# A change to a kernel

A Trainium2 kernel in raw Bass. Each change is traced through the code before it is run; then its result is given, and at the end why.

## The inputs

From the reference program:

~~~python
kernel_name = 'mk_adaln_ffn_d1_seqx_r4_23ee62'
~~~

The reference program's inputs, by name, type and shape:

~~~text
x: float32 [2, 1024, 256]
cond_256: float32 [2, 64]
L0_cond_q_right: float32 [4, 64]
L0_cond_spectral_gate: float32 [1, 1, 1, 64]
L0_ffn_Wr: float32 [8, 256]
L0_ffn_W1: float32 [8, 256, 1024]
L0_ffn_b1: float32 [8, 1024]
L0_ffn_W2: float32 [8, 1024, 256]
L0_ffn_b2: float32 [8, 256]
~~~

## The kernel

This version passes the check below. Parts that the changes do not touch are left out, as marked.

~~~python
from contextlib import ExitStack
import numpy as np
import concourse.bass as bass
from concourse import mybir
F32 = mybir.dt.float32
F32R = mybir.dt.float32r
ALU = mybir.AluOpType
ACT = mybir.ActivationFunctionType
AX = mybir.AxisListType
P = 128
EPS = 1e-8
def rotation_terms():
    w, x, y, z = range(4)
    B = [[(w, 1), (x, 1), (y, 1), (z, 1)],
         [(x, -1), (w, 1), (z, -1), (y, 1)],
         [(y, -1), (z, 1), (w, 1), (x, -1)],
         [(z, -1), (y, -1), (x, 1), (w, 1)]]
    J = [[0, -1, -1, -1], [1, 0, -1, 1], [1, 1, 0, -1], [1, -1, 1, 0]]
    component = np.zeros((4, 4, 4), int)
    sign = np.zeros((4, 4, 4), np.float32)
    for o in range(4):
        for c in range(4):
# ... lines 23 to 26 left out
def adaln_ffn(nc, x, small, columns, W1_first, W1_second, W1_mid, W1_late, W1_last, W2, b2, out):
    n_batch, n_seq, C = x.shape
    CHUNK = 2 * P
    NE = W1_first.shape[2] - CHUNK
    F = 2 * CHUNK + W1_mid.shape[2] + W1_late.shape[2] + W1_last.shape[2]
    LANES = C // 4
    BLOCK = 512
    N_BLOCKS = n_batch * n_seq // BLOCK
    LAST = N_BLOCKS - 1
    TT = BLOCK // P
    SQ = 32
    QUADS = P // SQ
    KC = C // P
    FT = F // P
    SLOTS = 4
    LAG = 2
    SINGLE = 5
    N_QUAT = 4 + 16 + 1
    WARM_UP = 6
    PIECES = [(0, 2), (2, 4), (4, 5), (5, 6), (6, 8)]
    LATE_W1 = 3
    LAST_W1 = 4
    W2_TILES = 2
    assert C == KC * P == CHUNK and KC == 2 and FT == PIECES[-1][1]
    x_blocks = x.rearrange("a (b p j) c -> (a b) p j c", p=P, j=TT)
    x_squares = x.rearrange("a (b t n) (q c) -> (a b) q t n c", t=SQ, n=QUADS * TT, q=QUADS)
    SQUARES = QUADS * TT
    out_squares = out.rearrange("a (b t n) (q c) -> (a b) q t n c", t=SQ, n=SQUARES, q=QUADS)
    HALF = BLOCK // 2
# ... lines 56 to 59 left out
    with ExitStack() as ctx:
        def sb(name, shape, dt=F32):
            return ctx.enter_context(nc.sbuf_tensor(name, shape, dt))
        def sem(name):
            return ctx.enter_context(nc.semaphore(name))
        ident = sb("ident", [P, P])
        lane_eye = sb("lane_eye", [P, SQ])
        AT_SIGNS = KC * N_QUAT
# ... lines 68 to 83 left out
        column_M = sb("column_M", [P, KC, 4])
# ... lines 85 to 90 left out
        M = sb("M", [P, KC, 4])
        R = sb("R", [P, KC * 4, SQ])
        inv_both = sb("inv_both", [P, KC])
        scale = sb("scale", [P, KC])
        w1_first = sb("w1_first", [P, KC, CHUNK + NE])
        w1_second = sb("w1_second", [P, KC, CHUNK])
        w1_mid = sb("w1_mid", [P, KC, P])
        w1_late = sb("w1_late", [P, 4, KC, P])
        w1_late_sum = sb("w1_late_sum", [P, KC, P])
        w1_last = sb("w1_last", [P, 4, KC, CHUNK])
        w1_last_sum = sb("w1_last_sum", [P, KC, CHUNK])
        b2_all = sb("b2_all", [P, C])
        w2 = sb("w2", [P, FT, C])
        w1_hi = sb("w1_hi", [P, KC, F], F32R)
        w1_lo = sb("w1_lo", [P, KC, F], F32R)
        wr_wide = sb("wr_wide", [P, KC, SQ])
        w2_parts = sb("w2_parts", [P, FT, 2, C], F32R)
# ... lines 108 to 135 left out
        acc = [ctx.enter_context(nc.psum_tensor(f"acc{j}", [P, 512], F32)) for j in range(TT)]
# ... lines 137 to 139 left out
        pre = [ctx.enter_context(nc.psum_tensor(f"pre{i}", [P, 512], F32)) for i in range(3)]
        lT_bank = ctx.enter_context(nc.psum_tensor("lT_bank", [P, 512], F32))
        logitsT = lT_bank[:, :].rearrange("p (j t) -> p j t", j=N_BLOCKS * TT)
        xT_ps = [bank[:, 0:HALF] for bank in (acc[2], pre[2])]
        first_fold_banks = [bank[:, 0:CHUNK] for bank in acc[:KC]]
        wr_ps = [bank[:, CHUNK:CHUNK + NE] for bank in acc[:KC]]
        fold_banks = [None, acc[3][:, :].rearrange("p (k f) -> p k f", k=KC),
                      lT_bank[:, 0:KC * P].rearrange("p (k f) -> p k f", k=KC)]
        q_loaded = sem("q_loaded")
        first_x_loaded = sem("first_x_loaded")
        first_sq_loaded = [sem(f"first_sq_loaded{h}") for h in range(2)]
        w1_first_loaded = [sem(f"w1_first_loaded{k}") for k in range(KC)]
        w1_loaded = [None] + [sem(f"w1_loaded{i}") for i in range(1, len(PIECES))]
        columns_loaded = sem("columns_loaded")
        column_signed_ready = sem("column_signed_ready")
        column_terms_ready = sem("column_terms_ready")
        column_pairs_ready = sem("column_pairs_ready")
        column_M_ready = sem("column_M_ready")
        w1_late_added = sem("w1_late_added")
        w1_last_added = sem("w1_last_added")
        w2_loaded = [sem(f"w2_loaded{i}") for i in range(FT // W2_TILES)]
        b2_loaded = sem("b2_loaded")
        last_x_loaded = sem("last_x_loaded")
        x_sq_loaded = [None] + [sem(f"x_sq_loaded{b}") for b in range(1, N_BLOCKS)]
        prob_all_loaded = [sem(f"prob_all_loaded{b}") for b in range(LAST)]
# ... lines 165 to 181 left out
        folded = sem("folded")
# ... lines 183 to 185 left out
        w1_hi_ready = sem("w1_hi_ready")
        w1_lo_ready = sem("w1_lo_ready")
        w2_hi_ready = sem("w2_hi_ready")
# ... lines 189 to 195 left out
        first_xT_lo_ready = sem("first_xT_lo_ready")
# ... lines 197 to 205 left out
        pre_done = sem("pre_done")
# ... lines 207 to 217 left out
        block = ctx.enter_context(nc.Block())
        def chunk(i):
            return slice(PIECES[i][0] * P, PIECES[i][1] * P)
        def sums(b, k):
            return acc[KC * (b % 2) + k][:, :]
        def pre_bank(b, f):
            return pre[(FT * b + f) % len(pre)]
        def turned(b):
            return KC * (b + 1)
        def all_stored(b):
            return 16 * QUADS * (b + 2)
        def store(engine, j):
            engine.wait_ge(y_ready, j + 1)
            engine.dma_start(out_blocks[LAST, :, j, :], y[:, j, :]).then_inc(stored, 16)
        @block.sync
        def _(sp):
            sp.dma_start(quats[:, :], small).then_inc(q_loaded, 16)
            sp.dma_start(x_first[:, :, :], first_half).then_inc(first_x_loaded, 16)
            def load_first_squares(h):
                for q in range(QUADS):
                    sp.dma_start(x_sq[0][q * SQ:(q + 1) * SQ, h * SQUARES // 2:(h + 1) * SQUARES // 2, :],
                                 first_squares[h, q]).then_inc(first_sq_loaded[h], 16)
            def load_squares(b):
                for q in range(QUADS):
                    sp.dma_start(x_sq[b][q * SQ:(q + 1) * SQ, :, :], x_squares[b, q]).then_inc(x_sq_loaded[b], 16)
            def spread_prob(b):
                sp.wait_ge(prob_ready, b + 1)
                for q in range(QUADS):
                    rows = prob_all[b][q * SQ:(q + 1) * SQ, :]
                    if b == 0:
                        for h in range(2):
                            sp.dma_start(rows[:, h * SQUARES // 2:(h + 1) * SQUARES // 2],
                                         prob[b][:, h * TT // 2:(h + 1) * TT // 2]).then_inc(prob_all_loaded[b], 16)
                    else:
                        sp.dma_start(rows, prob[b][:, :]).then_inc(prob_all_loaded[b], 16)
            load_first_squares(1)
            sp.dma_start(w1_mid[:, :, :], W1_mid).then_inc(w1_loaded[2], 16)
            def load_w2(i):
                tiles = slice(i * W2_TILES, (i + 1) * W2_TILES)
                sp.dma_start(w2[:, tiles, :], W2[i]).then_inc(w2_loaded[i], 16)
            def load_components(piece, source, loaded):
                by_component = source.rearrange("(o l) k f -> l o (k f)", o=4)
                for q in range(QUADS):
                    sp.dma_start(piece[q * SQ:(q + 1) * SQ, :, :, :].rearrange("l o k f -> l o (k f)"),
                                 by_component).then_inc(loaded, 16)
            sp.dma_start(column_quats[:, :], columns).then_inc(columns_loaded, 16)
            load_w2(0)
            load_components(w1_late, W1_late, w1_loaded[LATE_W1])
            load_w2(1)
            load_components(w1_last, W1_last, w1_loaded[LAST_W1])
            load_w2(2)
            load_squares(1)
            load_w2(3)
            load_first_squares(0)
            sp.dma_start(b2_all[:, :], b2.to_broadcast([P, C])).then_inc(b2_loaded, 16)
            load_squares(2)
            load_squares(3)
            sp.dma_start(x_last[:, :, :], x_blocks[LAST]).then_inc(last_x_loaded, 16)
            spread_prob(0)
            for b in range(LAST):
                if b + 1 < LAST:
                    spread_prob(b + 1)
                sp.wait_ge(out_ready, b + 1)
                for q in range(QUADS):
                    rows = out_sq[q * SQ:(q + 1) * SQ, :, :]
# ... lines 283 to 286 left out
                    else:
                        sp.dma_start(out_squares[b, q], rows).then_inc(stored, 16)
            for j in range(0, TT, 2):
                store(sp, j)
            sp.wait_ge(stored, all_stored(LAST - 1) + 16 * TT)
        @block.gpsimd
        def _(pool):
# ... lines 294 to 319 left out
            nc.gpsimd.tensor_tensor(column_M[:, :, :], column_pairs[:, :, :, 0], column_pairs[:, :, :, 1],
                                    ALU.add).then_inc(column_M_ready, 1)
            pool.wait_ge(max_ready, 1)
            nc.gpsimd.tensor_tensor(shifted[:, :, :], logits,
                                    logit_max[:, :].unsqueeze(2).to_broadcast([P, N_BLOCKS * TT, NE]),
                                    ALU.subtract).then_inc(shifted_ready, 1)
            pool.wait_ge(shifted_ready, 1)
            for b in range(N_BLOCKS):
# ... lines 328 to 330 left out
        def _(act):
            act.wait_ge(warm_zeroed, 1)
            for k in range(KC):
                act.dma_start(w1_first[:, k, :], W1_first[k]).then_inc(w1_first_loaded[k], 16)
            act.dma_start(w1_second[:, :, :], W1_second).then_inc(w1_loaded[1], 16)
            nc.scalar.activation(gelu_scratch[:, :], warm[:, :], ACT.Gelu)
            def split_x(b, k):
                act.wait_ge(x_turned, turned(b - 1) + k + 1)
                nc.scalar.activation(xT_hi[b % 2][:, k, :], xT[b][:, k, :], ACT.Copy,
                                     scale=scale[:, k:k + 1]).then_inc(xT_hi_ready, 1)
            def first_x_high(half, k):
                tokens = slice(half * HALF, (half + 1) * HALF)
                if half == 0:
                    act.wait_ge(first_x_turned, k + 1)
                    source = xT_ps[k]
                else:
                    act.wait_ge(x_turned, k + 1)
                    source = xT[0][:, k, tokens]
                nc.scalar.activation(xT_hi[0][:, k, tokens], source, ACT.Copy,
                                     scale=scale[:, k:k + 1]).then_inc(first_xT_hi_ready, 1)
            def copy_first_x():
                for k in range(KC):
                    act.wait_ge(first_xT_lo_ready, k + 1)
                    nc.scalar.activation(xT[0][:, k, 0:HALF], xT_ps[k], ACT.Copy).then_inc(xT_copied, 1)
            def first_w1_high(k):
                act.wait_ge(folded, k + 1)
                nc.scalar.activation(w1_hi[:, k, chunk(0)], first_fold_banks[k], ACT.Copy
                                     ).then_inc(w1_first_hi_ready, 1)
            def split_w1(i):
                act.wait_ge(folded, KC * (i + 1))
                nc.scalar.activation(w1_hi[:, :, chunk(i)], fold_banks[i], ACT.Copy).then_inc(w1_hi_ready, 1)
            def late_w1_high():
                act.wait_ge(w1_late_added, 4 * KC)
                nc.scalar.activation(w1_hi[:, :, chunk(LATE_W1)], w1_late_sum[:, :, :], ACT.Copy
                                     ).then_inc(w1_hi_ready, 1)
            def last_w1_high():
                act.wait_ge(w1_last_added, 4 * KC)
                nc.scalar.activation(w1_hi[:, :, chunk(LAST_W1)], w1_last_sum[:, :, :], ACT.Copy).then_inc(w1_hi_ready, 1)
            def gelu(b, f):
                act.wait_ge(pre_done, FT * b + f + 1)
                if f >= SLOTS:
                    act.wait_ge(acc_done, (FT - 1) * b + f + 1 - SLOTS)
                elif b > 0 and f == SLOTS - 1:
                    act.wait_ge(tile_done, TT * b)
                elif b > 0:
                    act.wait_ge(acc_done, (FT - 1) * (b - 1) + FT + f + 1 - SLOTS)
                s = f % SLOTS
                nc.scalar.activation(h_hi[:, s, :], pre_bank(b, f)[:, :], ACT.Gelu,
                                     bias=b1_cols[:, f:f + 1]).then_inc(h_hi_ready, 1)
                nc.scalar.activation(h_all[:, s, :], pre_bank(b, f)[:, :], ACT.Gelu,
                                     bias=b1_cols[:, f:f + 1]).then_inc(h_ready, 1)
            def add_bias(b):
                act.wait_ge(tile_done, TT * (b + 1))
                if b > 0:
                    act.wait_ge(y_turned, KC * b)
                for k in range(KC):
                    nc.scalar.activation(yT[:, k, :], sums(b, k), ACT.Identity, bias=b2_cols[:, k:k + 1]
                                         ).then_inc(yT_ready, 1)
            for k in range(KC):
                first_w1_high(k)
            act.wait_ge(scale_ready, 1)
            for k in range(KC):
                first_x_high(0, k)
            split_w1(1)
            for k in range(KC):
                first_x_high(1, k)
            copy_first_x()
            for b in range(N_BLOCKS):
                for f in range(FT):
                    gelu(b, f)
                    if b > 0 and f == 0:
                        add_bias(b - 1)
                    if b == 0 and f == 0:
                        split_w1(2)
                    if b == 0 and f == 1:
                        late_w1_high()
                    if b == 0 and f == 4:
                        last_w1_high()
                    if f == (5 if b == 0 else 4) and b < LAST:
                        for k in range(KC):
                            split_x(b + 1, k)
            for j in range(1, TT, 2):
                store(act, j)
        @block.vector
        def _(dve):
# ... lines 416 to 418 left out
            nc.vector.tensor_reduce(lane_eye[:, :], ident[:, :].rearrange("p (o l) -> p l o", l=SQ),
                                    AX.X, ALU.add).then_inc(lane_eye_ready, 1)
            def terms_of(k):
                dve.wait_ge(signed_ready, 1)
                nc.vector.tensor_tensor(terms[:, 4 * k:4 * k + 4, :],
                                        signed[:, k, :].rearrange("p (c t) -> p c t", t=4),
                                        left_terms[:, k, :].unsqueeze(1).to_broadcast([P, 4, 4]),
                                        ALU.mult).then_inc(terms_ready, 1)
            def sums_of(k):
                dve.wait_ge(terms_ready, k + 1)
                nc.vector.tensor_reduce(M[:, k, :], terms[:, 4 * k:4 * k + 4, :], AX.X, ALU.add).then_inc(M_ready, 1)
            def rotation(k):
                dve.wait_ge(M_ready, k + 1)
                nc.vector.tensor_tensor(R[:, 4 * k:4 * k + 4, :], lane_eye[:, :].unsqueeze(1).to_broadcast([P, 4, SQ]),
                                        M[:, k, :].unsqueeze(2).to_broadcast([P, 4, SQ]), ALU.mult).then_inc(R_ready, 1)
            dve.wait_ge(q_loaded, 16)
            nc.vector.tensor_tensor(signed[:, :, :], right_terms, signs.unsqueeze(1).to_broadcast([P, KC, 16]),
                                    ALU.mult).then_inc(signed_ready, 1)
            dve.wait_ge(eps_set, 1)
            nc.vector.tensor_tensor(squares[:, :, 0:2], left_terms[:, :, 0:2], left_terms[:, :, 0:2],
                                    ALU.mult).then_inc(squares_ready, 1)
            terms_of(0)
            nc.vector.tensor_tensor(squares[:, :, 3:7], right_terms[:, :, ::4], right_terms[:, :, ::4],
                                    ALU.mult).then_inc(squares_ready, 1)
            sums_of(0)
            terms_of(1)
            dve.wait_ge(lane_eye_ready, 1)
            rotation(0)
            dve.wait_ge(squares_ready, 2)
            nc.vector.tensor_reduce(norms[:, 0, :], squares[:, :, 0:3], AX.X, ALU.add).then_inc(norms_ready, 1)
            sums_of(1)
            nc.vector.tensor_reduce(norms[:, 1, :], squares[:, :, 3:8], AX.X, ALU.add).then_inc(norms_ready, 1)
            rotation(1)
            dve.wait_ge(inv_norms_ready, 1)
            nc.vector.tensor_tensor(inv_both[:, :], inv_norms[:, 0, :], inv_norms[:, 1, :],
                                    ALU.mult).then_inc(inv_both_ready, 1)
            dve.wait_ge(inv_both_ready, 1)
            nc.vector.tensor_tensor(scale[:, :], inv_both[:, :], gate.rearrange("p k o -> p (k o)"),
                                    ALU.mult).then_inc(scale_ready, 1)
            dve.wait_ge(scale_ready, 1)
            def split_x(b, k):
                dve.wait_ge(xT_hi_ready, KC * (b - 1) + k + 1)
                nc.vector.scalar_tensor_tensor(
                    out=xT_lo[b % 2][:, k, :], in0=xT[b][:, k, :], scalar=scale[:, k:k + 1],
                    in1=xT_hi[b % 2][:, k, :].bitcast(F32), op0=ALU.mult, op1=ALU.subtract).then_inc(xT_lo_ready, 1)
            def first_x_low(half):
                tokens = slice(half * HALF, (half + 1) * HALF)
                for k in range(KC):
                    dve.wait_ge(first_xT_hi_ready, KC * half + k + 1)
                    nc.vector.scalar_tensor_tensor(
                        out=xT_lo[0][:, k, tokens], in0=xT_ps[k] if half == 0 else xT[0][:, k, tokens],
                        scalar=scale[:, k:k + 1], in1=xT_hi[0][:, k, tokens].bitcast(F32), op0=ALU.mult,
                        op1=ALU.subtract).then_inc(first_xT_lo_ready, 1)
            def turn_first_x():
                dve.wait_ge(first_sq_loaded[1], 16 * QUADS)
                for k in range(KC):
                    nc.vector.transpose(
                        xT[0][:, k, HALF:BLOCK].rearrange("p (j t s) -> p j s t", j=TT // 2, s=QUADS),
                        x_sq[0][:, SQUARES // 2:SQUARES, k::KC].rearrange("p (s j) c -> p j s c", j=TT // 2)
                        ).then_inc(x_turned, 1)
            def first_w1_low(k):
                dve.wait_ge(w1_first_hi_ready, k + 1)
                nc.vector.tensor_tensor(w1_lo[:, k, chunk(0)], first_fold_banks[k],
                                        w1_hi[:, k, chunk(0)].bitcast(F32), ALU.subtract).then_inc(w1_first_lo_ready, 1)
            def take_router(k):
                nc.vector.tensor_scalar(wr_wide[:, k, 0:NE], wr_ps[k], scale[:, k:k + 1], None,
                                        ALU.mult).then_inc(wr_ready, 1)
            def split_w1(i):
                dve.wait_ge(w1_hi_ready, i)
                nc.vector.tensor_tensor(w1_lo[:, :, chunk(i)], fold_banks[i], w1_hi[:, :, chunk(i)].bitcast(F32),
                                        ALU.subtract).then_inc(w1_lo_ready, 1)
            def add_components(piece, total, half, added):
                for o in (0, 1) if half == 0 else (2, 3):
                    for k in range(KC):
                        if o == 0:
                            nc.vector.tensor_scalar(total[:, k, :], piece[:, 0, k, :], column_M[:, k, 0:1], None,
                                                    ALU.mult).then_inc(added, 1)
                        else:
                            dve.wait_ge(added, KC * (o - 1) + k + 1)
                            nc.vector.scalar_tensor_tensor(
                                out=total[:, k, :], in0=piece[:, o, k, :], scalar=column_M[:, k, o:o + 1],
                                in1=total[:, k, :], op0=ALU.mult, op1=ALU.add).then_inc(added, 1)
            def sum_late_w1(half):
                if half == 0:
                    dve.wait_ge(column_M_ready, 1)
                    dve.wait_ge(w1_loaded[LATE_W1], 16 * QUADS)
                add_components(w1_late, w1_late_sum, half, w1_late_added)
            def sum_last_w1(half):
                if half == 0:
                    dve.wait_ge(w1_loaded[LAST_W1], 16 * QUADS)
                add_components(w1_last, w1_last_sum, half, w1_last_added)
            def late_w1_low():
                dve.wait_ge(w1_hi_ready, LATE_W1)
                nc.vector.tensor_tensor(w1_lo[:, :, chunk(LATE_W1)], w1_late_sum[:, :, :],
                                        w1_hi[:, :, chunk(LATE_W1)].bitcast(F32), ALU.subtract).then_inc(w1_lo_ready, 1)
            def last_w1_low():
                dve.wait_ge(w1_hi_ready, LAST_W1)
                nc.vector.tensor_tensor(w1_lo[:, :, chunk(LAST_W1)], w1_last_sum[:, :, :],
                                        w1_hi[:, :, chunk(LAST_W1)].bitcast(F32), ALU.subtract).then_inc(w1_lo_ready, 1)
            def split_w2(i):
                tiles = slice(i * W2_TILES, (i + 1) * W2_TILES)
                dve.wait_ge(w2_loaded[i], 16)
                nc.vector.tensor_copy(w2_parts[:, tiles, 0, :], w2[:, tiles, :]).then_inc(w2_hi_ready, 1)
                dve.wait_ge(w2_hi_ready, i + 1)
                nc.vector.tensor_tensor(w2_parts[:, tiles, 1, :], w2[:, tiles, :],
                                        w2_parts[:, tiles, 0, :].bitcast(F32), ALU.subtract).then_inc(w2_lo_ready, 1)
            def turn_x(b):
                dve.wait_ge(x_sq_loaded[b], 16 * QUADS)
                for k in range(KC):
                    nc.vector.transpose(xT[b][:, k, :].rearrange("p (j t s) -> p j s t", j=TT, s=QUADS),
                                        x_sq[b][:, :, k::KC].rearrange("p (s j) c -> p j s c", j=TT)
                                        ).then_inc(x_turned, 1)
            def low_hidden(b, f):
                s = f % SLOTS
                dve.wait_ge(h_ready, FT * b + f + 1)
                nc.vector.tensor_tensor(h_lo[:, s, :], h_all[:, s, :], h_hi[:, s, :].bitcast(F32),
                                        ALU.subtract).then_inc(h_lo_ready, 1)
            def all_logits():
                dve.wait_ge(logitsT_done, 1)
                nc.vector.transpose(logits_wide[:, :, :], logitsT).then_inc(logits_turned, 1)
                dve.wait_ge(logits_turned, 1)
                nc.vector.tensor_reduce(logit_max[:, :], logits, AX.X, ALU.max).then_inc(max_ready, 1)
            def probability(b):
                dve.wait_ge(exps_ready, b + 1)
                nc.vector.tensor_reduce(exp_sum[:, :], exps[b][:, :, :], AX.X, ALU.add).then_inc(sum_ready, 1)
                dve.wait_ge(sum_ready, b + 1)
                nc.vector.reciprocal(inv_sum[:, :], exp_sum[:, :]).then_inc(inv_sum_ready, 1)
                dve.wait_ge(inv_sum_ready, b + 1)
                nc.vector.tensor_tensor(prob[b][:, :], exps[b][:, :, NE - 1], inv_sum[:, :], ALU.mult).then_inc(prob_ready, 1)
                dve.wait_ge(prob_ready, b + 1)
            def turn_sums(b, k):
                dve.wait_ge(yT_ready, KC * b + k + 1)
                if b > 1:
                    dve.wait_ge(weighed_ready, b - 1)
                n_parts = 2 if b == 0 else 1
                j = TT // n_parts
                for h in range(n_parts):
                    tokens = slice(h * BLOCK // n_parts, (h + 1) * BLOCK // n_parts)
                    rows = slice(h * SQUARES // n_parts, (h + 1) * SQUARES // n_parts)
                    last = nc.vector.transpose(y_sq[b % 2][:, rows, k::KC].rearrange("p (s j) c -> p j s c", j=j),
                                               yT[:, k, tokens].rearrange("p (j t s) -> p j s t", j=j, s=QUADS))
                last.then_inc(y_turned, 1)
            def weigh(b):
                dve.wait_ge(prob_all_loaded[b], 16 * QUADS * (2 if b == 0 else 1))
                dve.wait_ge(y_turned, KC * (b + 1))
                if b > 0:
                    dve.wait_ge(out_ready, b)
                nc.vector.tensor_tensor(weighed[:, :, :], y_sq[b % 2][:, :, :],
                                        prob_all[b][:, :].unsqueeze(2).to_broadcast([P, SQUARES, LANES]),
                                        ALU.mult).then_inc(weighed_ready, 1)
            def add_x(b):
                if b == 0:
                    for h in range(2):
                        dve.wait_ge(first_sq_loaded[h], 16 * QUADS)
                else:
                    dve.wait_ge(x_sq_loaded[b], 16 * QUADS)
                    dve.wait_ge(stored, all_stored(b - 1))
                dve.wait_ge(weighed_ready, b + 1)
                nc.vector.tensor_tensor(out_sq[:, :, :], weighed[:, :, :], x_sq[b][:, :, :], ALU.add).then_inc(out_ready, 1)
            def bias_and_x(j):
                dve.wait_ge(b2_loaded, 16)
                dve.wait_ge(last_x_loaded, 16)
                nc.vector.scalar_tensor_tensor(
                    out=rest[:, j, :], in0=b2_all[:, :], scalar=prob[LAST][:, j:j + 1], in1=x_last[:, j, :],
                    op0=ALU.mult, op1=ALU.add).then_inc(rest_ready, 1)
            def add_low(j):
                nc.vector.scalar_tensor_tensor(
                    out=part[:, j, :].rearrange("t (p k) -> t p k", k=KC), in0=by_channel[1][j],
                    scalar=prob[LAST][:, j:j + 1], in1=rest[:, j, :].rearrange("t (p k) -> t p k", k=KC),
                    op0=ALU.mult, op1=ALU.add).then_inc(part_ready, 1)
            def add_high(j):
                nc.vector.scalar_tensor_tensor(
                    out=y[:, j, :].rearrange("t (p k) -> t p k", k=KC), in0=by_channel[0][j],
                    scalar=prob[LAST][:, j:j + 1], in1=part[:, j, :].rearrange("t (p k) -> t p k", k=KC),
                    op0=ALU.mult, op1=ALU.add).then_inc(y_ready, 1)
            def last_lows():
                dve.wait_ge(acc_done, (FT - 1) * LAST + SINGLE)
                dve.wait_ge(rest_ready, TT)
                for j in range(TT):
                    add_low(j)
            def finish_last():
                dve.wait_ge(part_ready, TT)
                for j in range(TT):
                    dve.wait_ge(tile_done, TT * LAST + j + 1)
                    add_high(j)
            for k in range(KC):
                first_w1_low(k)
            turn_first_x()
            first_x_low(0)
            first_x_low(1)
            split_w1(1)
            dve.wait_ge(wr_padded, 1)
            for k in range(KC):
                take_router(k)
            split_w2(0)
            sum_late_w1(0)
            for b in range(N_BLOCKS):
                low_hidden(b, 0)
                if b == 0:
                    sum_late_w1(1)
                    split_w1(2)
                else:
                    turn_sums(b - 1, 0)
                if b == 2:
                    probability(0)
                low_hidden(b, 1)
                if b == 0:
                    split_w2(1)
                    late_w1_low()
                else:
                    turn_sums(b - 1, 1)
                if b == 2:
                    probability(1)
                low_hidden(b, 2)
                if b == 0:
                    sum_last_w1(0)
                if b == 1:
                    turn_x(2)
                if b == 2:
                    weigh(0)
                if b == LAST:
                    weigh(2)
                low_hidden(b, 3)
                if b == 0:
                    sum_last_w1(1)
                    split_w2(2)
                if b == 1:
                    turn_x(LAST)
                if b == 2:
                    add_x(0)
                if b == LAST:
# ... lines 650 to 681 left out
        def _(pe):
# ... lines 683 to 685 left out
            def first_fold():
                for k in range(KC):
                    pe.wait_ge(w1_first_loaded[k], 16)
                    pe.wait_ge(R_ready, k + 1)
                    nc.tensor.matmul(acc[k][:, 0:CHUNK + NE], R[:, 4 * k:4 * k + 4, :], w1_first[:, k, :],
                                     start=True, stop=True).then_inc(folded, 1)
            def turn_first_x():
                channels = x_first[:, :, :].rearrange("p j (m k) -> p j k m", k=KC)
                pe.wait_ge(ident_ready, 1)
                pe.wait_ge(first_x_loaded, 16)
                for k in range(KC):
                    for j in range(TT // 2):
                        last = nc.tensor.transpose(xT_ps[k][:, j * P:(j + 1) * P], channels[:, j, k], ident[:, :])
                    last.then_inc(first_x_turned, 1)
            def fold(i):
                pe.wait_ge(w1_loaded[i], 16)
                piece = [None, w1_second, w1_mid][i]
                for k in range(KC):
                    nc.tensor.matmul(fold_banks[i][:, k, :], R[:, 4 * k:4 * k + 4, :], piece[:, k, :],
                                     start=True, stop=True).then_inc(folded, 1)
            def router():
                pe.wait_ge(wr_ready, KC)
                pe.wait_ge(xT_copied, KC)
                pe.wait_ge(w1_lo_ready, 2)
                pe.wait_ge(x_turned, turned(LAST))
                for i in range(N_BLOCKS):
                    tokens = xT[i][:, :, :].rearrange("p k (j s t) -> p k s j t", j=TT, s=QUADS)
                    for k in range(KC):
                        for s in range(QUADS):
                            last = nc.tensor.matmul(lT_bank[s * SQ:(s + 1) * SQ, i * P:(i + 1) * P], wr_wide[:, k, :],
                                                    tokens[:, k, s, :, :], start=(k == 0), stop=(k == KC - 1),
                                                    tile_position=(0, s * SQ))
                last.then_inc(logitsT_done, 1)
            def opening():
                def products(w, part_of_x, half, f, ends=False):
                    tokens = slice(half * HALF, (half + 1) * HALF)
                    for k in range(KC):
                        last = nc.tensor.matmul(pre_bank(0, f)[:, tokens], w[:, k, f * P:(f + 1) * P], part_of_x[0][:, k, tokens],
                                                start=(w is w1_hi and part_of_x is xT_hi and half == 0 and k == 0),
                                                stop=(ends and k == KC - 1), skip_group_check=True)
                    return last
                pe.wait_ge(w1_first_hi_ready, KC)
                for half in range(2):
                    pe.wait_ge(first_xT_hi_ready, KC * (half + 1))
                    for f in range(2):
                        products(w1_hi, xT_hi, half, f)
                    if half == 0:
                        pe.wait_ge(w1_first_lo_ready, KC)
                    for f in range(2):
                        products(w1_lo, xT_hi, half, f)
                    if half == 0:
                        fold(2)
                for f in range(2):
                    for half in range(2):
                        pe.wait_ge(first_xT_lo_ready, KC * (half + 1))
                        last = products(w1_hi, xT_lo, half, f, ends=(half == 1))
                    last.then_inc(pre_done, 1)
            def first_product(b, f):
                if b == 0:
                    pe.wait_ge(w1_lo_ready, max(i for i, (first, _) in enumerate(PIECES) if first <= f))
                if b == 0 and f == 2:
                    pe.wait_ge(xT_copied, KC)
                else:
                    pe.wait_ge(h_ready, FT * b + f + 1 - len(pre))
                bank = pre_bank(b, f)
                cols = slice(f * P, (f + 1) * P)
                hi, lo = xT_hi[b % 2], xT_lo[b % 2]
                steps = [(w1_hi, hi, 0), (w1_hi, lo, 0), (w1_hi, hi, 1), (w1_hi, lo, 1), (w1_lo, hi, 0), (w1_lo, hi, 1)]
                for n, (w, part_of_x, k) in enumerate(steps):
                    last = nc.tensor.matmul(bank[:, :], w[:, k, cols], part_of_x[:, k, :],
                                            start=(n == 0), stop=(n == len(steps) - 1))
                last.then_inc(pre_done, 1)
            def turned_product(b, f):
                s = f % SLOTS
                if b == 0 and f % W2_TILES == 0:
                    pe.wait_ge(w2_lo_ready, f // W2_TILES + 1)
                if f == 0 and b == 0:
                    pe.wait_ge(w1_first_lo_ready, KC)
                    pe.wait_ge(wr_ready, KC)
                if f == 0 and b == 1:
                    pe.wait_ge(xT_copied, KC)
                    pe.wait_ge(w1_lo_ready, 1)
                if f == 0 and b > 1:
                    pe.wait_ge(yT_ready, KC * (b - 1))
# ... lines 770 to 775 left out
                for k in range(KC):
                    last = nc.tensor.matmul(sums(b, k), w2_parts[:, f, 0, k * P:(k + 1) * P], h_lo[:, s, :],
                                            start=False, stop=(f == FT - 1))
                    if f == FT - 1:
                        last.then_inc(tile_done, TT // KC)
                if f < FT - 1:
                    last.then_inc(acc_done, 1)
            def high(f, j):
                rows = h_hi[:, f % SLOTS, j * P:(j + 1) * P]
                if f < SINGLE:
                    nc.tensor.matmul(acc[j][:, :], rows, w2_parts[:, f, :, :], start=(f == 0), stop=False)
                else:
                    nc.tensor.matmul(acc_high[j], rows, w2_parts[:, f, 0, :], start=False, stop=False,
                                     skip_group_check=True)
                    nc.tensor.matmul(acc_high[j], rows, w2_parts[:, f, 1, :], start=False, stop=False,
                                     skip_group_check=True)
            def low(f, j):
                return nc.tensor.matmul(acc_high[j], h_lo[:, f % SLOTS, j * P:(j + 1) * P], w2_parts[:, f, 0, :],
                                        start=False, stop=(f in (SINGLE - 1, FT - 1)), skip_group_check=(f >= SINGLE))
            def second_product(f):
                pe.wait_ge(h_hi_ready, FT * LAST + f + 1)
                for j in range(TT):
                    if f == 0:
                        pe.wait_ge(yT_ready, KC * LAST if j // KC == (LAST - 1) % 2 else KC * (LAST - 1))
                    if f == SINGLE:
                        pe.wait_ge(part_ready, j + 1)
                    high(f, j)
                pe.wait_ge(h_lo_ready, FT * LAST + f + 1)
                for j in range(TT):
                    last = low(f, j)
                last.then_inc(acc_done, 1)
            def last_two():
                f = FT - 1
# ... lines 809 to 816 left out
                low(f - 1, TT - 1)
                for j in range(1, TT):
                    high(f, j)
                    low(f, j).then_inc(tile_done, 1)
            first_fold()
            turn_first_x()
            fold(1)
            opening()
            for b in range(N_BLOCKS):
                for f in range(FT):
                    if b > 0 or f > 1:
                        first_product(b, f)
                    if b > 0 and f == 0:
# ... lines 830 to 843 left out
def kernel(**inputs):
# ... lines 845 to 878 left out
    args = [nc.dram_tensor(f"in_{name}", a.shape, mybir.dt.from_np(a.dtype), kind="ExternalInput").ap()
            for name, a in arrays.items()]
    out = nc.dram_tensor("out", arrays["x"].shape, F32, kind="ExternalOutput").ap()
# ... lines 882 to 885 left out
~~~

## The check

Each version is built for the chip and then run in the instruction-level simulator with its race detector on. The run must end, and the outputs must be finite and agree with the reference within bounds. A version can fail by a data race, a semaphore race, a deadlock, NaN or inf, wrong values, a read of memory that it has not written, or a refusal by the build. The simulator fills memory that was never written with NaN and refuses most reads of bytes that still belong to an earlier tile.

## Change 1, to the kernel above

~~~diff
--- before.py
+++ after.py
@@ -44,6 +44,7 @@
     N_QUAT = 4 + 16 + 1
     WARM_UP = 6
     PIECES = [(0, 2), (2, 4), (4, 5), (5, 6), (6, 8)]
+    MID_W1 = 2
     LATE_W1 = 3
     LAST_W1 = 4
     W2_TILES = 2
@@ -94,7 +95,8 @@
         scale = sb("scale", [P, KC])
         w1_first = sb("w1_first", [P, KC, CHUNK + NE])
         w1_second = sb("w1_second", [P, KC, CHUNK])
-        w1_mid = sb("w1_mid", [P, KC, P])
+        w1_mid = sb("w1_mid", [P, 4, KC, P])
+        w1_mid_sum = sb("w1_mid_sum", [P, KC, P])
         w1_late = sb("w1_late", [P, 4, KC, P])
         w1_late_sum = sb("w1_late_sum", [P, KC, P])
         w1_last = sb("w1_last", [P, 4, KC, CHUNK])
@@ -143,8 +145,7 @@
         xT_ps = [bank[:, 0:HALF] for bank in (acc[2], pre[2])]
         first_fold_banks = [bank[:, 0:CHUNK] for bank in acc[:KC]]
         wr_ps = [bank[:, CHUNK:CHUNK + NE] for bank in acc[:KC]]
-        fold_banks = [None, acc[3][:, :].rearrange("p (k f) -> p k f", k=KC),
-                      lT_bank[:, 0:KC * P].rearrange("p (k f) -> p k f", k=KC)]
+        fold_bank = acc[3][:, :].rearrange("p (k f) -> p k f", k=KC)
         q_loaded = sem("q_loaded")
         first_x_loaded = sem("first_x_loaded")
         first_sq_loaded = [sem(f"first_sq_loaded{h}") for h in range(2)]
@@ -155,6 +156,7 @@
         column_terms_ready = sem("column_terms_ready")
         column_pairs_ready = sem("column_pairs_ready")
         column_M_ready = sem("column_M_ready")
+        w1_mid_added = sem("w1_mid_added")
         w1_late_added = sem("w1_late_added")
         w1_last_added = sem("w1_last_added")
         w2_loaded = [sem(f"w2_loaded{i}") for i in range(FT // W2_TILES)]
@@ -251,7 +253,6 @@
                     else:
                         sp.dma_start(rows, prob[b][:, :]).then_inc(prob_all_loaded[b], 16)
             load_first_squares(1)
-            sp.dma_start(w1_mid[:, :, :], W1_mid).then_inc(w1_loaded[2], 16)
             def load_w2(i):
                 tiles = slice(i * W2_TILES, (i + 1) * W2_TILES)
                 sp.dma_start(w2[:, tiles, :], W2[i]).then_inc(w2_loaded[i], 16)
@@ -260,8 +261,9 @@
                 for q in range(QUADS):
                     sp.dma_start(piece[q * SQ:(q + 1) * SQ, :, :, :].rearrange("l o k f -> l o (k f)"),
                                  by_component).then_inc(loaded, 16)
+            load_w2(0)
             sp.dma_start(column_quats[:, :], columns).then_inc(columns_loaded, 16)
-            load_w2(0)
+            load_components(w1_mid, W1_mid, w1_loaded[MID_W1])
             load_components(w1_late, W1_late, w1_loaded[LATE_W1])
             load_w2(1)
             load_components(w1_last, W1_last, w1_loaded[LAST_W1])
@@ -356,9 +358,23 @@
                 act.wait_ge(folded, k + 1)
                 nc.scalar.activation(w1_hi[:, k, chunk(0)], first_fold_banks[k], ACT.Copy
                                      ).then_inc(w1_first_hi_ready, 1)
-            def split_w1(i):
-                act.wait_ge(folded, KC * (i + 1))
-                nc.scalar.activation(w1_hi[:, :, chunk(i)], fold_banks[i], ACT.Copy).then_inc(w1_hi_ready, 1)
+            def second_w1_high():
+                act.wait_ge(folded, KC * 2)
+                nc.scalar.activation(w1_hi[:, :, chunk(1)], fold_bank, ACT.Copy).then_inc(w1_hi_ready, 1)
+            def first_component(i, piece, total, added):
+                act.wait_ge(column_M_ready, 1)
+                act.wait_ge(w1_loaded[i], 16 * QUADS)
+                for k in range(KC):
+                    nc.scalar.activation(total[:, k, :], piece[:, 0, k, :], ACT.Copy,
+                                         scale=column_M[:, k, 0:1]).then_inc(added, 1)
+            def w2_high(i):
+                tiles = slice(i * W2_TILES, (i + 1) * W2_TILES)
+                act.wait_ge(w2_loaded[i], 16)
+                nc.scalar.activation(w2_parts[:, tiles, 0, :], w2[:, tiles, :], ACT.Copy).then_inc(w2_hi_ready, 1)
+            def mid_w1_high():
+                act.wait_ge(w1_mid_added, 4 * KC)
+                nc.scalar.activation(w1_hi[:, :, chunk(MID_W1)], w1_mid_sum[:, :, :], ACT.Copy
+                                     ).then_inc(w1_hi_ready, 1)
             def late_w1_high():
                 act.wait_ge(w1_late_added, 4 * KC)
                 nc.scalar.activation(w1_hi[:, :, chunk(LATE_W1)], w1_late_sum[:, :, :], ACT.Copy
@@ -391,21 +407,29 @@
             act.wait_ge(scale_ready, 1)
             for k in range(KC):
                 first_x_high(0, k)
-            split_w1(1)
+            second_w1_high()
             for k in range(KC):
                 first_x_high(1, k)
             copy_first_x()
+            w2_high(0)
+            first_component(MID_W1, w1_mid, w1_mid_sum, w1_mid_added)
             for b in range(N_BLOCKS):
                 for f in range(FT):
                     gelu(b, f)
                     if b > 0 and f == 0:
                         add_bias(b - 1)
-                    if b == 0 and f == 0:
-                        split_w1(2)
                     if b == 0 and f == 1:
+                        mid_w1_high()
+                        first_component(LATE_W1, w1_late, w1_late_sum, w1_late_added)
+                        w2_high(1)
+                    if b == 0 and f == 2:
                         late_w1_high()
-                    if b == 0 and f == 4:
+                    if b == 0 and f == 3:
+                        first_component(LAST_W1, w1_last, w1_last_sum, w1_last_added)
+                        w2_high(2)
                         last_w1_high()
+                    if b == 0 and f == 6:
+                        w2_high(3)
                     if f == (5 if b == 0 else 4) and b < LAST:
                         for k in range(KC):
                             split_x(b + 1, k)
@@ -483,30 +507,34 @@
             def take_router(k):
                 nc.vector.tensor_scalar(wr_wide[:, k, 0:NE], wr_ps[k], scale[:, k:k + 1], None,
                                         ALU.mult).then_inc(wr_ready, 1)
-            def split_w1(i):
-                dve.wait_ge(w1_hi_ready, i)
-                nc.vector.tensor_tensor(w1_lo[:, :, chunk(i)], fold_banks[i], w1_hi[:, :, chunk(i)].bitcast(F32),
+            def second_w1_low():
+                dve.wait_ge(w1_hi_ready, 1)
+                nc.vector.tensor_tensor(w1_lo[:, :, chunk(1)], fold_bank, w1_hi[:, :, chunk(1)].bitcast(F32),
                                         ALU.subtract).then_inc(w1_lo_ready, 1)
             def add_components(piece, total, half, added):
-                for o in (0, 1) if half == 0 else (2, 3):
+                for o in (1,) if half == 0 else (2, 3):
                     for k in range(KC):
-                        if o == 0:
-                            nc.vector.tensor_scalar(total[:, k, :], piece[:, 0, k, :], column_M[:, k, 0:1], None,
-                                                    ALU.mult).then_inc(added, 1)
-                        else:
-                            dve.wait_ge(added, KC * (o - 1) + k + 1)
-                            nc.vector.scalar_tensor_tensor(
-                                out=total[:, k, :], in0=piece[:, o, k, :], scalar=column_M[:, k, o:o + 1],
-                                in1=total[:, k, :], op0=ALU.mult, op1=ALU.add).then_inc(added, 1)
+                        dve.wait_ge(added, KC * (o - 1) + k + 1)
+                        nc.vector.scalar_tensor_tensor(
+                            out=total[:, k, :], in0=piece[:, o, k, :], scalar=column_M[:, k, o:o + 1],
+                            in1=total[:, k, :], op0=ALU.mult, op1=ALU.add).then_inc(added, 1)
+            def sum_mid_w1(half):
+                if half == 0:
+                    dve.wait_ge(column_M_ready, 1)
+                    dve.wait_ge(w1_loaded[MID_W1], 16 * QUADS)
+                add_components(w1_mid, w1_mid_sum, half, w1_mid_added)
             def sum_late_w1(half):
                 if half == 0:
-                    dve.wait_ge(column_M_ready, 1)
                     dve.wait_ge(w1_loaded[LATE_W1], 16 * QUADS)
                 add_components(w1_late, w1_late_sum, half, w1_late_added)
             def sum_last_w1(half):
                 if half == 0:
                     dve.wait_ge(w1_loaded[LAST_W1], 16 * QUADS)
                 add_components(w1_last, w1_last_sum, half, w1_last_added)
+            def mid_w1_low():
+                dve.wait_ge(w1_hi_ready, MID_W1)
+                nc.vector.tensor_tensor(w1_lo[:, :, chunk(MID_W1)], w1_mid_sum[:, :, :],
+                                        w1_hi[:, :, chunk(MID_W1)].bitcast(F32), ALU.subtract).then_inc(w1_lo_ready, 1)
             def late_w1_low():
                 dve.wait_ge(w1_hi_ready, LATE_W1)
                 nc.vector.tensor_tensor(w1_lo[:, :, chunk(LATE_W1)], w1_late_sum[:, :, :],
@@ -518,7 +546,6 @@
             def split_w2(i):
                 tiles = slice(i * W2_TILES, (i + 1) * W2_TILES)
                 dve.wait_ge(w2_loaded[i], 16)
-                nc.vector.tensor_copy(w2_parts[:, tiles, 0, :], w2[:, tiles, :]).then_inc(w2_hi_ready, 1)
                 dve.wait_ge(w2_hi_ready, i + 1)
                 nc.vector.tensor_tensor(w2_parts[:, tiles, 1, :], w2[:, tiles, :],
                                         w2_parts[:, tiles, 0, :].bitcast(F32), ALU.subtract).then_inc(w2_lo_ready, 1)
@@ -606,32 +633,32 @@
             turn_first_x()
             first_x_low(0)
             first_x_low(1)
-            split_w1(1)
+            second_w1_low()
             dve.wait_ge(wr_padded, 1)
             for k in range(KC):
                 take_router(k)
             split_w2(0)
-            sum_late_w1(0)
+            sum_mid_w1(0)
             for b in range(N_BLOCKS):
                 low_hidden(b, 0)
                 if b == 0:
-                    sum_late_w1(1)
-                    split_w1(2)
+                    sum_mid_w1(1)
                 else:
                     turn_sums(b - 1, 0)
                 if b == 2:
                     probability(0)
                 low_hidden(b, 1)
                 if b == 0:
+                    mid_w1_low()
+                    sum_late_w1(0)
                     split_w2(1)
-                    late_w1_low()
                 else:
                     turn_sums(b - 1, 1)
                 if b == 2:
                     probability(1)
                 low_hidden(b, 2)
                 if b == 0:
-                    sum_last_w1(0)
+                    sum_late_w1(1)
                 if b == 1:
                     turn_x(2)
                 if b == 2:
@@ -640,6 +667,8 @@
                     weigh(2)
                 low_hidden(b, 3)
                 if b == 0:
+                    late_w1_low()
+                    sum_last_w1(0)
                     sum_last_w1(1)
                     split_w2(2)
                 if b == 1:
@@ -697,16 +726,14 @@
                     for j in range(TT // 2):
                         last = nc.tensor.transpose(xT_ps[k][:, j * P:(j + 1) * P], channels[:, j, k], ident[:, :])
                     last.then_inc(first_x_turned, 1)
-            def fold(i):
-                pe.wait_ge(w1_loaded[i], 16)
-                piece = [None, w1_second, w1_mid][i]
-                for k in range(KC):
-                    nc.tensor.matmul(fold_banks[i][:, k, :], R[:, 4 * k:4 * k + 4, :], piece[:, k, :],
+            def second_fold():
+                pe.wait_ge(w1_loaded[1], 16)
+                for k in range(KC):
+                    nc.tensor.matmul(fold_bank[:, k, :], R[:, 4 * k:4 * k + 4, :], w1_second[:, k, :],
                                      start=True, stop=True).then_inc(folded, 1)
             def router():
                 pe.wait_ge(wr_ready, KC)
                 pe.wait_ge(xT_copied, KC)
-                pe.wait_ge(w1_lo_ready, 2)
                 pe.wait_ge(x_turned, turned(LAST))
                 for i in range(N_BLOCKS):
                     tokens = xT[i][:, :, :].rearrange("p k (j s t) -> p k s j t", j=TT, s=QUADS)
@@ -733,13 +760,11 @@
                         pe.wait_ge(w1_first_lo_ready, KC)
                     for f in range(2):
                         products(w1_lo, xT_hi, half, f)
-                    if half == 0:
-                        fold(2)
-                for f in range(2):
-                    for half in range(2):
-                        pe.wait_ge(first_xT_lo_ready, KC * (half + 1))
+                    pe.wait_ge(first_xT_lo_ready, KC * (half + 1))
+                    for f in range(2):
                         last = products(w1_hi, xT_lo, half, f, ends=(half == 1))
-                    last.then_inc(pre_done, 1)
+                        if half == 1:
+                            last.then_inc(pre_done, 1)
             def first_product(b, f):
                 if b == 0:
                     pe.wait_ge(w1_lo_ready, max(i for i, (first, _) in enumerate(PIECES) if first <= f))
@@ -820,7 +845,7 @@
                     low(f, j).then_inc(tile_done, 1)
             first_fold()
             turn_first_x()
-            fold(1)
+            second_fold()
             opening()
             for b in range(N_BLOCKS):
                 for f in range(FT):
~~~

### Trace

1. Hunks in order.
   - Constant `MID_W1 = 2`.
   - SBUF: `w1_mid` grows from `[P, KC, P]` to `[P, 4, KC, P]`; new `w1_mid_sum [P, KC, P]`.
   - `fold_banks` becomes `fold_bank` on `acc[3]`; the view of `lT_bank` goes.
   - New semaphore `w1_mid_added`.
   - SP: the plain load of `w1_mid` goes; `load_w2(0)` moves before `column_quats`; `load_components(w1_mid, W1_mid, w1_loaded[MID_W1])` is added.
   - ACT: `second_w1_high`, `first_component`, `w2_high`, `mid_w1_high` are added, with new places in block 0.
   - DVE: `add_components` drops o = 0; `sum_mid_w1` and `mid_w1_low` are new; `split_w2` drops its copy; block 0 is reordered.
   - PE: `fold(2)` goes, `router` loses `wait_ge(w1_lo_ready, 2)`, and `opening` takes its low products per half.

2. SBUF growth. `w1_mid` goes from 2*128*4 = 1024 to 4096 bytes per partition, and `w1_mid_sum` adds 1024, so 4096 more in all. The total is not formable, since allocations are left out; the growth is small.

3. Layout of the mid piece. `by_component = source.rearrange("(o l) k f -> l o (k f)", o=4)` on `[128, 2, 128]` gives `[32, 4, 256]`. The SBUF side `piece[q*32:(q+1)*32]` becomes `[32, 4, 256]`, with partitions in dim 0 only. Is the row meaning the same as under the fold? `lane_eye` reduces `"p (o l) -> p l o"`, so row p pairs with lane p % 32, the same (o l) split. `column_M[:, k, o]` weights the four components as it does for the late piece. Four DMAs of 16 give 64, matched by `16 * QUADS`. The host packing is in the left-out part of `kernel`; the printed shapes agree.

4. Operands on ACT. `nc.scalar.activation(total[:, k, :], piece[:, 0, k, :], ACT.Copy, scale=column_M[:, k, 0:1])` has an SBUF source and destination and a `[P, 1]` scale, a form ScalarE takes. `column_M` is written by Pool, and `act.wait_ge(column_M_ready, 1)` covers it. `w2_high` writes an F32R tensor from F32, after `w2_loaded[i]` reaches 16. DVE then waits `w2_hi_ready >= i + 1`; all these increments now come from ACT in order i = 0, 1, 2, 3, so each count names its own increment.

5. PSUM after the fold is gone. `router` wrote into `lT_bank`, which `fold(2)` used to occupy; its wait for `w1_lo_ready` 2 protected the DVE read of that bank. Now neither ACT nor DVE reads a fold there, so the removed wait had only that duty. `acc[3]` keeps `folded >= 4` on ACT and `w1_hi_ready >= 1` on DVE. The PE wait `w1_lo_ready >= 1` at b == 1 still stands before the acc banks 2 and 3 are taken.

6. `opening`. For f = 0 the start flag is true only for w1_hi, xT_hi, half 0, k 0. The order is now hi/hi, lo/hi, hi/lo for half 0, then for half 1. The skill's PSUM page says a matmul without `first_mm` overwrites where the bit is clear and adds where it is set. Half 1 columns were cleared by the half 0 start and are first overwritten by hi/hi. Each bank gets one start. `pre_done` receives one increment per f in half 1, so 2 in all. `first_xT_lo_ready >= 2` needs DVE `first_x_low(0)`, which waits only for ACT and the earlier loads, with no circle back to PE half 1.

7. Block 0 progress.
   - ACT after `gelu(0,1)` waits `w1_mid_added >= 8`: two from ACT, six from DVE, the last four in `sum_mid_w1(1)` after `low_hidden(0, 0)`, which needs only `gelu(0,0)`.
   - `mid_w1_low` waits `w1_hi_ready >= 2`, the second increment.
   - After `gelu(0,2)`, `late_w1_high` waits for 8; DVE reaches `sum_late_w1(1)` after `split_w2(1)`, whose high comes from `w2_high(1)` in ACT's f == 1 slot, already issued.
   - After `gelu(0,3)`, ACT issues the last component, `w2_high(2)`, then waits 8 on `w1_last_added`; DVE gets there through `late_w1_low`, which needs `w1_hi_ready` 3.
   - PE at f = 2, 3 needs `w1_lo_ready` 1, at f = 4 needs 2, at 5 needs 3, at 6 needs 4.
   - No circle shows. The places of `last_w1_low` and `split_w2(3)` are left out, so their relation to `w2_high(3)` after `gelu(0,6)` stays open.

8. The component chain across two engines. Before the change all eight increments of an `added` semaphore came from the in-order DVE queue. Now ACT gives two: A0 (k = 0) and A1 (k = 1), from `first_component`. DVE gives D(o,k). Its waits are `dve.wait_ge(added, KC * (o - 1) + k + 1)`.
   - D(1,0) waits for 1. Only A0 can give it, as ACT finishes in order and no D has run.
   - D(1,1) waits for 2. Available increments are A0, A1 and D(1,0). Does 2 mean A1?

9. Test of that question with values. A0 completes: value 1. D(1,0) passes, runs, and increments: value 2. A1 may still be running on ACT. D(1,1)'s wait for 2 is then met by A0 + D(1,0), yet it reads `total[:, 1, :]`, which A1 writes. Equally, 2 can be A0 + A1. Different sets of increments meet one wait, and the one that matters is not forced.

10. Does some other wait order A1 before D(1,1)? For the mid piece DVE has `w2_hi_ready >= 1`, from `w2_high(0)`, which ACT issues before `first_component`; then `column_M_ready` and `w1_loaded[MID_W1]`, from Pool and DMA. `low_hidden(0, 0)` with `h_ready >= 1` would follow A1, but DVE reaches it only after `sum_mid_w1(0)`. None covers A1.

11. The later pieces. Late: before `sum_late_w1(0)` DVE waits `w1_hi_ready >= 2` (from `mid_w1_high`, before A0) and the load. `split_w2(1)`, whose high follows A1, comes after the sum. Last: `low_hidden(0, 3)` and `late_w1_low` rest on ACT work before `first_component`. The same hole is in all three.

12. Later counts. D(2,0) waits for 3, D(2,1) for 4. D(1,1) is ahead of them on the DVE queue, and with A1 late the value 3 could be A0 + D(1,0) + D(1,1), again without A1. Only the wait for 8 on ACT names every increment. In likely timing A1 follows A0 closely and D(1,0) takes about as long, so the values may come out right; but the increments of A1 and D(1,0) have no order between them, and that does not depend on timing.

13. Weighing. Layout, PSUM reuse, the removed router wait and the visible waits for progress hold. The fault is the `added` semaphore, shared by ACT and DVE, with its wait for 2 satisfiable by A0 + D(1,0) or A0 + A1. The unordered write and read of `total[:, 1, :]` is its consequence and could be named as a data race, but the ambiguous wait is likely met first, in `sum_mid_w1(0)`. The forecast is a semaphore race.

Verdict before the run: it fails with a semaphore race (chance of passing: 6 in 100).

### Result

The version failed with a semaphore race.

~~~text
SemaphoreRace: DVE (I-429) waits for semaphore $115 w1_mid_added >= 2, which can be met by Activation (I-197) (incremented it to 2) and also by DVE (I-427) (incremented it to 3): on hardware the wait may pass after either.
~~~

## Trying a fix

Steps 8 and 9 found it. I-429 is D(1,1), waiting for `w1_mid_added` 2; I-197 is A1, which reached 2, and I-427 is D(1,0), which reached 3. D(1,0) must itself wait for both ACT increments; the shared helper mends mid, late and last.

~~~diff
--- before.py
+++ after.py
@@ -515,5 +515,5 @@
                 for o in (1,) if half == 0 else (2, 3):
                     for k in range(KC):
-                        dve.wait_ge(added, KC * (o - 1) + k + 1)
+                        dve.wait_ge(added, max(KC, KC * (o - 1) + k + 1))
                         nc.vector.scalar_tensor_tensor(
                             out=total[:, k, :], in0=piece[:, o, k, :], scalar=column_M[:, k, o:o + 1],
~~~

D(1,0) now needs 2, which only A0 and A1 can give, so its own increment is ordered after theirs and the second wait for 2 is safe. The waits for 3 to 6 then count DVE increments in queue order, and ACT's wait for 8 is unchanged. ACT issues both parts without waiting for DVE between them, so no circle arises. What remains is a hidden fault, chiefly the left-out place of `split_w2(3)` against `w2_high(3)`; a pass is likely. Chance of passing: 87 in 100.

The patched version passed the check.

The run confirms that both `wait_ge` calls for 2 now rest on both ACT products; nothing was run on a chip. "D(1,0) must itself wait for both ACT increments" is too strong: it reads only `total[:, 0, :]`, and a semaphore of ACT's own would also do. The patch cures the fault with more order than needed, giving up that sum's overlap with A1. The place of `split_w2(3)` was left out; no deadlock showed.

## Why change 1 failed

The deciding rule concerns an increment that a wait for at least a count did not count: it is safe when it is ordered after the wait, or after the increments that the wait counted. D(1,1)'s wait for 2 counted A0 and A1 in this run, and D(1,0)'s increment was ordered neither after that wait nor after A1. In the first kernel all eight came from the in-order DVE queue, which protected this wait. A chip could be harmed: the Trainium skill's architecture page has engines run in parallel, ordered only by semaphores, so DVE may read `total[:, 1, :]` before ACT has written it. How often was not tested.

The trace in hindsight. Steps 8 and 9 decided it; step 10 ruled out any other wait that would order A1. Step 12 is false for two of the three pieces. In the mid piece D(2,0) comes after `low_hidden(0, 0)`, whose `h_ready` wait follows A1 on ACT, and in the late piece it comes after `split_w2(1)`, whose `w2_hi_ready >= 2` follows A1, so A1 has finished before those waits for 3. Only in the last piece, where `sum_last_w1(0)` and `sum_last_w1(1)` stand together, can the wait for 3 be passed without A1. The forecast does not rest on this.

The other numbers recount: 3072 + 1024 = 4096 bytes, and two ACT plus six DVE increments make 8. Step 12's remark on likely timing is a guess, and steps 3 and 7 leave the host packing and the places of `last_w1_low` and `split_w2(3)` open. The patched version keeps the layout, the `opening` order, the dropped router wait and the ACT placement, so its pass settles those doubts for the simulator. The same hole in the late and last pieces, named in step 11, is closed by the one line in the shared `add_components`.

To carry over. When one step of an in-order chain moves to another engine but keeps incrementing the chain's semaphore, list for each wait every set of increments that can reach its value. Check that the producer it needs is in all of them or is ordered by another wait, and that each increment it does not count is ordered after the wait or after those it counts.
